# A change to a kernel

A Trainium2 kernel in Tile for eight cores. Each change is traced through the code before it is run; then its result is given, and at the end why.

## The inputs

From the reference program:

~~~python
kernel_name = 'mk_flamingo_gated_d1_seqx_r4_eba8a0'
~~~

The reference program's inputs, by name, type and shape, before any split over the cores:

~~~text
x: bfloat16 [2, 1024, 256]
ctx_1024: bfloat16 [2, 77, 256]
g_xattn: bfloat16 [1]
g_ffn: bfloat16 [1]
L0_xattn_Wq: bfloat16 [256, 256]
L0_xattn_bq: bfloat16 [256]
L0_xattn_Wk: bfloat16 [256, 256]
L0_xattn_bk: bfloat16 [256]
L0_xattn_Wv: bfloat16 [256, 256]
L0_xattn_bv: bfloat16 [256]
L0_xattn_Wo: bfloat16 [256, 256]
L0_xattn_bo: bfloat16 [256]
L0_ffn_router_w: bfloat16 [256, 8]
L0_ffn_w_in: bfloat16 [8, 256, 256]
L0_ffn_b_in: bfloat16 [8, 256]
L0_ffn_w_out: bfloat16 [8, 256, 256]
L0_ffn_b_out: bfloat16 [8, 256]
~~~

## The kernel

This version passes the check below.

~~~python
from contextlib import ExitStack
from concourse import bass, mybir
from concourse.replica_groups import get_dma_mask_from_physical, logical_to_physical_core_id
from concourse.libnrt import CoreAddress
F32 = mybir.dt.float32
BF16 = mybir.dt.bfloat16
U32 = mybir.dt.uint32
ACTF = mybir.ActivationFunctionType
ALU = mybir.AluOpType
AX = mybir.AxisListType
P = 128
NT = 2
D = 256
KV = 77
NH = 16
NE = 8
EPS = 1e-5
def input_shard_spec():
    return {
        "x": ("core_a", ("core_b", "hbm"), None),
        "ctx_1024": ("core_a", None, None),
    }
class Ctx:
    pass
def kernel(tc, ins, outs):
    with ExitStack() as es:
        k = Ctx()
        k.tc, k.nc, k.ins = tc, tc.nc, ins
        k.out = outs[0]
        k.const = es.enter_context(tc.sbuf_pool(name="const", bufs=1))
        k.work = es.enter_context(tc.sbuf_pool(name="work", bufs=2))
        k.ps1 = es.enter_context(tc.psum_pool(name="ps1", bufs=8))
        es.enter_context(tc.manual_schedule())
        k.es = es
        body(k)
def body(k):
    nc, ins, const, ps1 = k.nc, k.ins, k.const, k.ps1
    ident = const.tile([P, P], BF16, name="ident")
    nc.vector.memset(ident[:], 0.0)
    nc.gpsimd.affine_select(out=ident[:], in_=ident[:], compare_op=ALU.not_equal, fill=1.0,
                            base=0, pattern=[[-1, P]], channel_multiplier=1)
    k.ident = ident
    brow = const.tile([P, P], BF16, name="brow")
    nc.vector.memset(brow[:], 0.0)
    k.wz = const.tile([P, 512], BF16, name="wz")
    nc.vector.memset(k.wz[:], 1.0)
    k.nhalf = const.tile([P, 1], F32, name="nhalf")
    nc.vector.memset(k.nhalf[:], -0.5)
    edum = const.tile([P, 1], F32, name="edum")
    nc.vector.memset(edum[:], 0.0)
    x = ins["x"]
    x_sb = [const.tile([P, D], BF16, name=f"x_sb{t}") for t in range(NT)]
    k.x_sb = x_sb
    ctx_sb = const.tile([KV, D], BF16, name="ctx_sb")
    wn = {nm: const.tile([P, 2, D], BF16, name=f"n_{nm}") for nm in ("Wq", "Wk", "Wv", "Wo")}
    def load_w(eng, nm):
        eng.dma_start(out=wn[nm][:], in_=ins["L0_xattn_" + nm][:, :].rearrange("(c p) d -> p c d", p=P))
    nc.sync.dma_start(out=x_sb[0][:], in_=x[0, 0:P])
    load_w(nc.scalar, "Wk")
    nc.sync.dma_start(out=ctx_sb[:], in_=ins["ctx_1024"][0])
    load_w(nc.sync, "Wq")
    nc.sync.dma_start(out=x_sb[1][:], in_=x[0, P:2 * P])
    nc.scalar.activation(out=edum[:], in_=edum[:], func=ACTF.Exp)
    for r0, nm in ((0, "L0_xattn_bq"), (4, "L0_xattn_bk")):
        nc.gpsimd.dma_start(out=brow[r0:r0 + 4, :].rearrange("c (i r) -> c i r", i=4)[:, :, 0:16],
                            in_=ins[nm][:].rearrange("(c i r) -> c i r", c=4, i=4))
    load_w(nc.sync, "Wv")
    g_sb = const.tile([P, 2], BF16, name="g_sb")
    nc.sync.dma_start(out=g_sb[:, 0:1], in_=ins["g_xattn"][:].partition_broadcast(P))
    nc.sync.dma_start(out=g_sb[:, 1:2], in_=ins["g_ffn"][:].partition_broadcast(P))
    load_w(nc.sync, "Wo")
    bv_row = const.tile([1, D], BF16, name="bv_row")
    nc.sync.dma_start(out=bv_row[:], in_=ins["L0_xattn_bv"][:].unsqueeze(0))
    bo_bc = const.tile([P, D], BF16, name="bo_bc")
    nc.sync.dma_start(out=bo_bc[:], in_=ins["L0_xattn_bo"][:].partition_broadcast(P))
    k.bin_sb = bin_sb = const.tile([P, P], BF16, name="bin_sb")
    nc.gpsimd.memset(bin_sb[:], 0.0)
    nc.sync.dma_start(out=bin_sb[0:16, :], in_=ins["L0_ffn_b_in"][:, :].flatten().rearrange("(a p) -> a p", p=P))
    k.rw_sb = const.tile([P, 2, NE], BF16, name="rw_sb")
    nc.sync.dma_start(out=k.rw_sb[:], in_=ins["L0_ffn_router_w"][:, :].rearrange("(c p) e -> p c e", p=P), allow_slow_non_contiguous=True)
    k.bout_sb = const.tile([P, D], BF16, name="bout_sb")
    nc.vector.memset(k.bout_sb[:], 0.0)
    nc.sync.dma_start(out=k.bout_sb[0:NE, :], in_=ins["L0_ffn_b_out"][:, :])
    k.win = const.tile([P, NE, 2, D], BF16, name="win")
    k.wout = const.tile([P, NE, 2, D], BF16, name="wout")
    for nm, dst in (("L0_ffn_w_in", k.win), ("L0_ffn_w_out", k.wout)):
        for e0 in (0, 4):
            nc.sync.dma_start(out=dst[:, e0:e0 + 4], in_=ins[nm][e0:e0 + 4].rearrange("e (c p) h -> p e c h", p=P))
    wkT = const.tile([P, 2, NH, 32], BF16, name="wkT")
    wqT = const.tile([P, 2, NH, 32], BF16, name="wqT")
    nc.vector.memset(wkT[:], 0.0)
    nc.vector.memset(wqT[:], 0.0)
    k.m_pad = [[const.tile([P, P], BF16, name=f"m_pad{t}{f}") for f in range(2)] for t in range(NT)]
    k.p_pad = [const.tile([P, P], BF16, name=f"p_pad{t}") for t in range(NT)]
    vaug = const.tile([KV, NH, 17], BF16, name="vaug")
    nc.gpsimd.memset(vaug[:, :, 16:17], 1.0)
    k.vaug = vaug
    k.pb = const.tile([P, NE, NT, P], BF16, name="pb")
    k.hT = const.tile([P, 2, NT, P], BF16, name="hT")
    k.top2 = [const.tile([P, NE], F32, name=f"top2{t}") for t in range(NT)]
    for t in range(NT):
        nc.gpsimd.memset(k.top2[t][:], -3.0e38)
    tg = const.tile([P, 2], F32, name="tg")
    k.tg = tg
    def transpose_w(nm):
        ps = ps1.tile([P, 2, D], BF16, name=f"tp_{nm}", tag="s")
        for ic in range(2):
            for ob in range(2):
                nc.tensor.transpose(ps[:, ic, ob * P:(ob + 1) * P], wn[nm][:, ob, ic * P:(ic + 1) * P], ident[:])
        return ps
    def warm(n, w=512):
        d = ps1.tile([P, 512], F32, name="warm", tag="s")
        for _ in range(n):
            nc.tensor.matmul(d[:, 0:w], lhsT=k.wz[:, 0:P], rhs=k.wz[:, 0:w], start=True, stop=True)
    k.warm = warm
    heads = lambda ap: ap.rearrange("p c (h r) -> p c h r", r=16)
    xn = [const.tile([P, D], BF16, name=f"xn{t}") for t in range(NT)]
    xnT = [const.tile([P, 2, P], BF16, name=f"xnT{t}") for t in range(NT)]
    k.qT = [const.tile([P, 4, P], BF16, name=f"qT{t}") for t in range(NT)]
    def x_tr(t):
        xps = ps1.tile([P, 2, P], F32, name="xps", tag="s")
        for ic in range(2):
            nc.tensor.matmul(xps[:, ic, :], lhsT=xn[t][:, ic * P:(ic + 1) * P], rhs=(st1 if t else st0).dg[:], start=True, stop=True)
        return xps
    def q_bias(t, rng=range(2)):
        out = []
        for c2 in rng:
            qps = ps1.tile([P, 2, P], F32, name="qps", tag="s")
            nc.tensor.matmul(qps[:], lhsT=brow[:], rhs=ident[:, 2 * c2:2 * c2 + 2].unsqueeze(2).to_broadcast([P, 2, P]), start=True, stop=False)
            out.append(qps)
        return out
    def q_mm(t, out):
        for c2 in range(2):
            for cc in range(2):
                c = 2 * c2 + cc
                for ic in range(2):
                    nc.tensor.matmul(out[c2][:, cc, :], lhsT=wqT[:, ic, 4 * c:4 * c + 4, :], rhs=xnT[t][:, ic, :],
                                     start=(ic == 0 and (t, c2) == (0, 0)), stop=(ic == 1 if (t, c2) == (0, 0) else cc == 1 and ic == 1))
    def q_copy(copy, t, c2, qps):
        copy(out=k.qT[t][:, 2 * c2:2 * c2 + 2], in_=qps[c2][:])
    warm(4)
    warm(1, 256)
    kw = transpose_w("Wk")
    st0 = ln_stats(k, x_sb[0][:], None, None, xn[0])
    ind = const.tile([P, 32], BF16, name="ind")
    with nc.allow_low_precision(reason="0/1 sums"):
        nc.vector.tensor_reduce(out=ind[:], in_=ident[:].rearrange("p (i r) -> p r i", i=4),
                                axis=AX.X, op=ALU.add, negate=True)
    k.ind = ind
    for t in range(NT):
        for f in range(2):
            nc.gpsimd.memset(k.m_pad[t][f][:], 0.0)
    cps = ps1.tile([P, 2, KV + 3], BF16, name="cps", tag="s")
    for ic in range(2):
        nc.tensor.transpose(cps[:, ic, 0:KV], ctx_sb[:, ic * P:(ic + 1) * P], ident[0:KV, 0:KV])
    nc.scalar.copy(out=wkT[:, :, :, 0:16], in_=heads(kw[:]))
    qw = transpose_w("Wq")
    ln_diag(k, st0)
    ctxT = const.tile([P, 2, KV], BF16, name="ctxT")
    nc.scalar.copy(out=ctxT[:], in_=cps[:, :, 0:KV])
    xp0 = x_tr(0)
    bps = ps1.tile([P, 8], BF16, name="bps", tag="s")
    nc.tensor.transpose(bps[:], brow[0:8, :], ident[0:8, 0:8])
    nc.scalar.copy(out=wqT[:, :, :, 0:16], in_=heads(qw[:]))
    bcol = const.tile([P, 8], F32, name="bcol")
    st1 = ln_stats(k, x_sb[1][:], None, lambda: nc.vector.tensor_copy(out=bcol[:], in_=bps[:]), xn[1])
    for t in range(NT):
        nc.gpsimd.memset(k.p_pad[t][:], 0.0)
    nc.scalar.copy(out=xnT[0][:], in_=xp0[:])
    kps = ps1.tile([P, 4, KV], F32, name="kps", tag="s")
    for c in range(4):
        for ic in range(2):
            nc.tensor.matmul(kps[:, c, :], lhsT=wkT[:, ic, 4 * c:4 * c + 4, :], rhs=ctxT[:, ic, :], start=(ic == 0), stop=(ic == 1))
    kT = const.tile([P, 4, KV], BF16, name="kT")
    k.kT = kT
    nc.vector.tensor_tensor(out=kT[:], in0=kps[:], in1=bcol[:, 4:8].unsqueeze(2).to_broadcast([P, 4, KV]), op=ALU.add)
    q0 = [ps1.tile([P, 2, P], F32, name="qps", tag="s")] + q_bias(0, (1,))
    nc.scalar.activation(out=tg[:], in_=g_sb[:], func=ACTF.Tanh)
    k.every = [const.tile([P, 8, D], BF16, name=f"every{t}") for t in range(NT)]
    k.cc = k.es.enter_context(k.tc.collective(replica_groups=[list(range(8))], shared_outs=[e[:] for e in k.every], sems=2 * NT))
    q_mm(0, q0)
    vw = transpose_w("Wv")
    ln_diag(k, st1)
    nc.vector.tensor_tensor(out=k.qT[0][:, 0:2], in0=q0[0][:], in1=bcol[:, 0:2].unsqueeze(2).to_broadcast([P, 2, P]), op=ALU.add)
    q_copy(nc.scalar.copy, 0, 1, q0)
    xp1 = x_tr(1)
    nc.scalar.copy(out=xnT[1][:], in_=xp1[:])
    A = [Ctx(), Ctx()]
    att_s(k, A, 0, range(4))
    q1 = q_bias(1)
    wvT = const.tile([P, 2, D], BF16, name="wvT")
    nc.scalar.copy(out=wvT[:], in_=vw[:])
    att_max(k, A, 0, 0)
    att_max(k, A, 0, 1)
    q_mm(1, q1)
    q_copy(nc.scalar.copy, 1, 0, q1)
    q_copy(nc.scalar.copy, 1, 1, q1)
    bo_s = const.tile([P, D], BF16, name="bo_s")
    nc.gpsimd.tensor_scalar(out=bo_s[:], in0=bo_bc[:], scalar1=tg[:, 0:1], scalar2=0.0, op0=ALU.mult, op1=ALU.add)
    k.bo_s = bo_s
    vps = ps1.tile([KV, D], F32, name="vps", tag="s")
    nc.tensor.matmul(vps[:], lhsT=k.wz[0:1, 0:KV], rhs=bv_row[:], start=True, stop=False)
    for ic in range(2):
        nc.tensor.matmul(vps[:], lhsT=ctxT[:, ic, :], rhs=wvT[:, ic, :], start=False, stop=(ic == 1))
    nc.scalar.copy(out=vaug[:, :, 0:16], in_=vps[:].rearrange("p (h d) -> p h d", h=NH))
    att_max(k, A, 0, 2)
    att_mT(k, A, 0, 0)
    att_st_qk(k, A, 0, 0)
    att_s(k, A, 1, range(0, 2))
    att_st_max(k, A, 0, 0)
    att_max(k, A, 0, 3)
    att_max(k, A, 1, 0)
    att_mT(k, A, 0, 1)
    att_st_qk(k, A, 0, 1)
    att_s(k, A, 1, range(2, 4))
    att_st_max(k, A, 0, 1)
    att_max(k, A, 1, 1)
    att_max(k, A, 1, 2)
    att_mT(k, A, 1, 0)
    att_st(k, A, 1, 0)
    att_max(k, A, 1, 3)
    att_st_qk(k, A, 1, 1)
    att_mT(k, A, 1, 1)
    att_pv(k, A, 0)
    att_st_max(k, A, 1, 1)
    ow = transpose_w("Wo")
    k.woT = const.tile([P, 2, D], BF16, name="woT")
    nc.vector.tensor_scalar(out=k.woT[:], in0=ow[:], scalar1=tg[:, 0:1], scalar2=None, op0=ALU.mult)
    ibp = ps1.tile([P, 16], BF16, name="ibp", tag="s")
    nc.tensor.transpose(ibp[:], bin_sb[0:16, :], ident[0:16, 0:16])
    att_o1(k, A, 0, nc.vector.tensor_copy)
    att_res(k, A, 0)
    warm(1, 128)
    att_o2(k, A, 0)
    gdum = const.tile([P, 1], F32, name="gdum")
    nc.scalar.activation(out=gdum[:], in_=edum[:], func=ACTF.Gelu_apprx_tanh)
    for a in A:
        a.g = {}
        a.gt = {}
        a.ph = {}
        a.pys = {}
    for a in A:
        a.h = k.work.tile([P, D], BF16, name="h")
    po1 = att_po(k, A, 1)
    A[0].ls = ln_stats(k, A[0].pa[:], lambda: att_rec(k, A, 1, po1), None, A[0].h, now=False)
    att_x1(k, A, 0)
    att_on(k, A, 1, po1)
    A[0].ls.centre()
    k.bincol = const.tile([P, 16], F32, name="bincol")
    warm(1)
    warm(1, 128)
    att_res(k, A, 1)
    att_o1(k, A, 1, nc.scalar.copy)
    ln_diag(k, A[0].ls)
    nc.vector.tensor_copy(out=k.bincol[:], in_=ibp[:])
    moe_bias(k, A, (0,), 0)
    att_h(k, A, 0, nc.scalar.copy)
    moe_bias(k, A, (0,), 1)
    moe_bias(k, A, (0,), 2)
    att_o2(k, A, 1)
    lps0 = router_mm(k, A, 0)
    for e in range(4):
        if e > 2:
            moe_bias(k, A, (0,), e)
        moe_in(k, A, (0,), e)
    def r0a():
        router_max(k, A, 0, lps0)
    def r0b():
        router_nb(k, A, 0)
    A[1].ls = ln_stats(k, A[1].pa[:], r0a, r0b, A[1].h)
    router_top2(k, A, 0)
    router_rep(k, A, 0, lps0)
    router_th(k, A, 0, lps0)
    ln_diag(k, A[1].ls)
    router_mk(k, A, 0)
    moe_bias(k, A, (0,), 4)
    moe_in(k, A, (0,), 4)
    out_mm(k, A, 0, 0)
    att_h(k, A, 1, nc.scalar.copy, lambda: router_den(k, A, 0))
    out_mm(k, A, 0, 1)
    att_x1(k, A, 1)
    router_ex(k, A, 0)
    router_p(k, A, 0)
    out_mm(k, A, 0, 2)
    lps1 = router_mm(k, A, 1)
    moe_in(k, A, (0, 1), 5)
    router_max(k, A, 1, lps1)
    router_nb(k, A, 1)
    router_top2(k, A, 1)
    router_rep(k, A, 1, lps1)
    router_th(k, A, 1, lps1)
    post_acc(k, A, 0, 0)
    router_mk(k, A, 1)
    g6 = moe_in(k, A, (0, 1), 6, defer=True)
    pb_mm(k, A, 0, 4, nc.scalar.copy)
    g6()
    router_den(k, A, 1)
    router_ex(k, A, 1, lambda: post_acc(k, A, 0, 1), lambda: pre_w(k, A, 0, 4))
    post_acc(k, A, 0, 2)
    moe_in(k, A, (0, 1), 7)
    g10 = moe_in(k, A, (1,), 0, defer=True)
    g11 = moe_in(k, A, (1,), 1, defer=True)
    out_mm(k, A, 0, 3)
    router_p(k, A, 1, lambda: pre_w(k, A, 0, 5))
    g12 = moe_in(k, A, (1,), 2, defer=True)
    out_acc(k, A, 0, 4, start=True)
    g10()
    ptp0 = p_tr(k, A, 0)
    g13 = moe_in(k, A, (1,), 3, defer=True)
    pb_mm(k, A, 1, 4, nc.scalar.copy)
    g11()
    g12()
    g13()
    pre_w(k, A, 0, 6)
    out_acc(k, A, 0, 5)
    post_acc(k, A, 0, 3)
    out_acc(k, A, 0, 6)
    pre_w(k, A, 0, 7)
    nc.vector.tensor_copy(out=A[0].pT[:], in_=ptp0[:])
    out_mm(k, A, 1, 0)
    pre_w(k, A, 1, 7, nc.gpsimd)
    pre_w(k, A, 1, 6, nc.gpsimd)
    out_acc(k, A, 0, 7)
    k.nc.tensor.matmul(A[0].py[:], lhsT=A[0].pT[:], rhs=k.bout_sb[:], start=False, stop=True)
    pre_w(k, A, 1, 5)
    post_acc(k, A, 1, 0)
    final(k, A, 0, A[0].acc)
    gather(k, A[0].mine, 0)
    moe_bias(k, A, (1,), 4)
    moe_in(k, A, (1,), 4)
    out_acc(k, A, 1, 5, start=True)
    out_mm(k, A, 1, 1)
    post_acc(k, A, 1, 1)
    ptp1 = p_tr(k, A, 1)
    nc.scalar.copy(out=A[1].pT[:], in_=ptp1[:])
    out_mm(k, A, 1, 2)
    post_acc(k, A, 1, 2)
    out_acc(k, A, 1, 7)
    pre_w(k, A, 1, 4)
    out_mm(k, A, 1, 3)
    out_acc(k, A, 1, 6)
    bias_mm(k, A, 1)
    post_acc(k, A, 1, 3)
    out_acc(k, A, 1, 4, stop=True)
    final(k, A, 1, A[1].acc)
    gather(k, A[1].mine, 1)
def ln_stats(k, src, b1=None, b2=None, dst=None, now=True):
    nc, work = k.nc, k.work
    r = Ctx()
    st = work.tile([P, 6], F32, name="bst")
    mv = work.tile([P, 2], F32, name="mv")
    r.rs = work.tile([P, 1], F32, name="rs")
    nc.vector.bn_stats(out=st[:], in_=src)
    if b1 is not None:
        b1()
    nc.vector.bn_aggr(out=mv[:], in_=st[:])
    if b2 is not None:
        b2()
    ve = work.tile([P, 1], F32, name="ve")
    nc.vector.tensor_scalar(out=ve[:], in0=mv[:, 1:2], scalar1=EPS, scalar2=None, op0=ALU.add)
    nc.gpsimd.tensor_tensor(out=r.rs[:], in0=ve[:], in1=k.nhalf[:], op=ALU.pow)
    r.centre = lambda: nc.vector.tensor_scalar(out=dst[:], in0=src, scalar1=mv[:, 0:1], scalar2=None, op0=ALU.subtract)
    if now:
        r.centre()
    return r
def ln_diag(k, r):
    r.dg = k.work.tile([P, P], BF16, name="dg")
    k.nc.vector.tensor_scalar(out=r.dg[:], in0=k.ident[:], scalar1=r.rs[:], scalar2=None, op0=ALU.mult)
def att_s(k, A, t, rng):
    nc = k.nc
    a = A[t]
    if not hasattr(a, "s"):
        a.s = {}
    for i in rng:
        a.s[i] = k.ps1.tile([P, 4, KV], F32, name=f"s{i}", tag="s")
    for c in range(4):
        for i in rng:
            rows = slice(32 * i, 32 * i + 16)
            nc.tensor.matmul(a.s[i][:, c, :], lhsT=k.qT[t][rows, c, :], rhs=k.kT[rows, c, :], start=True, stop=True)
def att_max(k, A, t, i):
    nc = k.nc
    with nc.allow_low_precision(reason="true max rounded to bf16"):
        nc.vector.tensor_reduce(out=k.m_pad[t][i // 2][:, 32 * i:32 * i + 4], in_=A[t].s[i][:], axis=AX.X, op=ALU.max)
def att_mT(k, A, t, f):
    nc = k.nc
    a = A[t]
    mps = k.ps1.tile([P, P], BF16, name="mps", tag="s")
    nc.tensor.transpose(mps[:], k.m_pad[t][f][:], k.ident[:])
    if f == 0:
        a.mT = [k.work.tile([P, P], BF16, name=f"mT{j}") for j in range(2)]
    rows = slice(64 * f, 64 * f + 64)
    nc.vector.tensor_copy(out=a.mT[f][rows, :], in_=mps[rows, :])
def att_st_qk(k, A, t, f):
    nc = k.nc
    a = A[t]
    if f == 0:
        a.pt = [k.work.tile([KV, 4, P], BF16, name=f"pt{i}") for i in range(4)]
    ii = (2 * f, 2 * f + 1)
    a.sts = {i: k.ps1.tile([KV, 4, P], F32, name=f"st{i}", tag="s") for i in ii}
    for c in range(4):
        for i in ii:
            rows = slice(32 * i, 32 * i + 16)
            nc.tensor.matmul(a.sts[i][:, c, :], lhsT=k.kT[rows, c, :], rhs=k.qT[t][rows, c, :], start=(c == 0), stop=False)
def att_st_max(k, A, t, f):
    nc = k.nc
    a = A[t]
    for c in range(4):
        for i in a.sts:
            rows = slice(32 * i, 32 * i + 16)
            nc.tensor.matmul(a.sts[i][:, c, :], lhsT=k.ind[rows, c:c + 1].to_broadcast([16, KV]), rhs=a.mT[f][rows, :],
                             start=False, stop=(c == 3))
    for i, st in a.sts.items():
        nc.scalar.activation(out=a.pt[i][:], in_=st[:], func=ACTF.Exp, scale=0.25)
def att_st(k, A, t, f):
    att_st_qk(k, A, t, f)
    att_st_max(k, A, t, f)
def att_po(k, A, t):
    nc = k.nc
    po = k.ps1.tile([P, NH, 17], F32, name="po", tag="s")
    for i in range(4):
        for c in range(4):
            h = 4 * c + i
            nc.tensor.matmul(po[:, h, :], lhsT=A[t].pt[i][:, c, :], rhs=k.vaug[:, h, :], start=True, stop=True)
    return po
def att_rec(k, A, t, po):
    A[t].rec = k.work.tile([P, NH], F32, name="rec")
    k.nc.vector.reciprocal(out=A[t].rec[:], in_=po[:, :, 16])
def att_on(k, A, t, po):
    a = A[t]
    a.on = k.work.tile([P, D], BF16, name="on")
    k.nc.vector.tensor_tensor(out=a.on[:].rearrange("p (h d) -> p h d", h=NH), in0=po[:, :, 0:16],
                              in1=a.rec[:].unsqueeze(2).to_broadcast([P, NH, 16]), op=ALU.mult)
def att_pv(k, A, t):
    po = att_po(k, A, t)
    att_rec(k, A, t, po)
    att_on(k, A, t, po)
def att_o1(k, A, t, copy):
    nc = k.nc
    a = A[t]
    ops_ = k.ps1.tile([P, 2, P], BF16, name="ops", tag="s")
    for ic in range(2):
        nc.tensor.transpose(ops_[:, ic, :], a.on[:, ic * P:(ic + 1) * P], k.ident[:])
    a.oT = k.work.tile([P, 2, P], BF16, name="oT")
    copy(out=a.oT[:], in_=ops_[:])
def att_res(k, A, t):
    nc = k.nc
    a = A[t]
    a.pa = k.ps1.tile([P, D], F32, name="pa", tag="s")
    nc.tensor.matmul(a.pa[:], lhsT=k.ident[:], rhs=k.x_sb[t][:], start=True, stop=False)
    nc.tensor.matmul(a.pa[:], lhsT=k.ident[:], rhs=k.bo_s[:], start=False, stop=False)
def att_o2(k, A, t):
    nc = k.nc
    a = A[t]
    for ic in range(2):
        nc.tensor.matmul(a.pa[:], lhsT=a.oT[:, ic, :], rhs=k.woT[:, ic, :], start=False, stop=(ic == 1))
def att_x1(k, A, t):
    a = A[t]
    a.x1 = k.work.tile([P, D], F32, name="x1")
    k.nc.scalar.copy(out=a.x1[:], in_=a.pa[:])
def att_h(k, A, t, copy, before=None):
    nc = k.nc
    a = A[t]
    for ic in range(2):
        hps = k.ps1.tile([P, P], F32, name="hps", tag="s")
        nc.tensor.matmul(hps[:], lhsT=a.h[:, ic * P:(ic + 1) * P], rhs=a.ls.dg[:], start=True, stop=True)
        if ic and before:
            before()
        (nc.vector.tensor_copy if ic else copy)(out=k.hT[:, ic, t, :], in_=hps[:])
def router_mm(k, A, t):
    nc = k.nc
    lps = k.ps1.tile([P, NE], F32, name="lps", tag="s")
    for ic in range(2):
        nc.tensor.matmul(lps[:], lhsT=k.hT[:, ic, t, :], rhs=k.rw_sb[:, ic, :], start=(ic == 0), stop=(ic == 1))
    return lps
def router_max(k, A, t, lps):
    a = A[t]
    a.mx = k.work.tile([P, NE], F32, name="mx")
    k.nc.vector.max(out=a.mx[:], in_=lps[:])
def router_nb(k, A, t):
    a = A[t]
    a.nb = k.work.tile([P, 1], F32, name="nb")
    k.nc.vector.tensor_scalar(out=a.nb[:], in0=a.mx[:, 0:1], scalar1=-0.5, scalar2=None, op0=ALU.mult)
def router_th(k, A, t, lps):
    a = A[t]
    a.th = k.work.tile([P, NE], F32, name="th")
    k.nc.scalar.activation(out=a.th[:], in_=lps[:], func=ACTF.Tanh, scale=0.5, bias=a.nb[:])
def router_top2(k, A, t):
    k.nc.vector.tensor_copy(out=k.top2[t][:, 0:2], in_=A[t].mx[:, 0:2])
def router_rep(k, A, t, lps):
    A[t].rep = k.work.tile([P, NE], F32, name="rep")
    k.nc.vector.match_replace(out=A[t].rep[:], in_to_replace=k.top2[t][:], in_values=lps[:], imm_value=3.0e38)
def router_mk(k, A, t):
    A[t].mk = k.work.tile([P, NE], F32, name="mk")
    k.nc.vector.tensor_scalar(out=A[t].mk[:], in0=A[t].rep[:], scalar1=2.9e38, scalar2=k.tg[:, 1:2], op0=ALU.is_ge, op1=ALU.mult)
def router_den(k, A, t):
    a = A[t]
    a.den = k.work.tile([P, NE], F32, name="den")
    k.nc.vector.tensor_scalar(out=a.den[:], in0=a.th[:], scalar1=-1.0, scalar2=1.0, op0=ALU.mult, op1=ALU.add)
def router_ex(k, A, t, b1=None, b2=None):
    nc, work = k.nc, k.work
    a = A[t]
    den = a.den
    a.ex = work.tile([P, NE], F32, name="ex")
    a.sm = work.tile([P, 1], F32, name="sm")
    if b1:
        b1()
    nc.vector.reciprocal(out=den[:], in_=den[:])
    if b2:
        b2()
    nc.vector.scalar_tensor_tensor(out=a.ex[:], in0=a.th[:], scalar=1.0, in1=den[:], op0=ALU.add, op1=ALU.mult, accum_out=a.sm[:])
def router_p(k, A, t, b1=None):
    nc, work = k.nc, k.work
    a = A[t]
    rs = work.tile([P, 1], F32, name="rsm")
    nc.vector.reciprocal(out=rs[:], in_=a.sm[:])
    if b1:
        b1()
    a.p = work.tile([P, NE], F32, name="p32")
    nc.vector.scalar_tensor_tensor(out=k.p_pad[t][:, 0:NE], in0=a.ex[:], scalar=rs[:], in1=a.mk[:], op0=ALU.mult, op1=ALU.mult)
    nc.vector.scalar_tensor_tensor(out=a.p[:], in0=a.ex[:], scalar=rs[:], in1=a.mk[:], op0=ALU.mult, op1=ALU.mult)
def p_tr(k, A, t):
    nc = k.nc
    a = A[t]
    ptp = k.ps1.tile([P, P], BF16, name="ptp", tag="s")
    nc.tensor.transpose(ptp[:], k.p_pad[t][:], k.ident[:])
    a.pT = k.work.tile([P, P], BF16, name="pT")
    return ptp
def pb_mm(k, A, t, e0, copy):
    nc = k.nc
    pbp = k.ps1.tile([P, 4, P], F32, name="pbp", tag="s")
    for j in range(4):
        nc.tensor.matmul(pbp[:, j, :], lhsT=k.p_pad[t][:, e0 + j:e0 + j + 1].to_broadcast([P, P]), rhs=k.ident[:], start=True, stop=True)
    copy(out=k.pb[:, e0:e0 + 4, t, :], in_=pbp[:])
def bias_mm(k, A, t):
    k.nc.tensor.matmul(A[t].py[:], lhsT=A[t].pT[:], rhs=k.bout_sb[:], start=False, stop=False)
def moe_bias(k, A, ts, e):
    n = len(ts)
    A[ts[0]].ph[e] = ph = k.ps1.tile([P, 2, n * P], F32, name="ph", tag="s")
    k.nc.tensor.matmul(ph[:], lhsT=k.bin_sb[:], rhs=k.ident[:, 2 * e:2 * e + 2].unsqueeze(2).to_broadcast([P, 2, n * P]), start=True, stop=False)
def moe_in(k, A, ts, e, defer=False):
    nc = k.nc
    n = len(ts)
    ph = A[ts[0]].ph.get(e)
    biased = ph is not None
    if not biased:
        ph = k.ps1.tile([P, 2, n * P], F32, name="ph", tag="s")
    g = k.work.tile([P, 2, n, P], BF16, name=f"g{n}", bufs=10)
    for j, t in enumerate(ts):
        A[t].g[e] = g[:, :, j, :]
    for hc in range(2):
        for ic in range(2):
            nc.tensor.matmul(ph[:, hc], lhsT=k.win[:, e, ic, hc * P:(hc + 1) * P], rhs=k.hT[:, ic, ts[0]:ts[0] + n, :],
                             start=(not biased and ic == 0), stop=((hc == 1 or not biased) and ic == 1))
    def gelu():
        if biased:
            nc.scalar.activation(out=g[:].rearrange("p c t q -> p c (t q)"), in_=ph[:], func=ACTF.Gelu_apprx_tanh)
            return
        for hc in range(2):
            b = 2 * e + hc
            nc.scalar.activation(out=g[:, hc], in_=ph[:, hc], func=ACTF.Gelu_apprx_tanh, bias=k.bincol[:, b:b + 1])
    if defer:
        return gelu
    gelu()
def out_mm(k, A, t, e):
    nc = k.nc
    a = A[t]
    py = a.pys[e] = k.ps1.tile([P, D], F32, name="py", tag="s")
    for hc in range(2):
        nc.tensor.matmul(py[:], lhsT=a.g[e][:, hc, :], rhs=k.wout[:, e, hc, :], start=(hc == 0), stop=(hc == 1))
def post_acc(k, A, t, e, dst=None):
    a = A[t]
    src = a.x1
    if e > 0:
        src = a.acc
    else:
        a.acc = k.work.tile([P, D], F32, name="acc")
    k.nc.vector.scalar_tensor_tensor(out=(dst or a.acc)[:], in0=a.pys[e][:], scalar=a.p[:, e:e + 1], in1=src[:], op0=ALU.mult, op1=ALU.add)
def pre_w(k, A, t, e, eng=None):
    gm = k.work.tile([P, 2, P], BF16, name="gm", bufs=8)
    (eng or k.nc.vector).tensor_tensor(out=gm[:], in0=A[t].g[e], in1=k.pb[:, e, t, :].unsqueeze(1).to_broadcast([P, 2, P]), op=ALU.mult)
    A[t].g[e] = gm
def out_acc(k, A, t, e, start=False, stop=False):
    nc = k.nc
    a = A[t]
    if start:
        a.py = k.ps1.tile([P, D], F32, name="pya", tag="s")
    for hc in range(2):
        nc.tensor.matmul(a.py[:], lhsT=a.g[e][:, hc, :], rhs=k.wout[:, e, hc, :], start=(start and hc == 0), stop=(stop and hc == 1))
def final(k, A, t, other, dt=BF16):
    a = A[t]
    a.mine = k.work.tile([P, D], dt, name="fin" + str(t))
    k.nc.vector.tensor_tensor(out=a.mine[:], in0=a.py[:], in1=other[:], op=ALU.add)
def gather(k, mine, t):
    nc, tc, cc = k.nc, k.tc, k.cc
    ov = k.out[:, :, :].flatten_outer_dims().rearrange("(r t p) d -> t p r d", r=8, t=NT)
    every = k.every[t]
    for arm in tc.SwitchCoreId([mybir.EngineType.Pool, mybir.EngineType.SP]):
        rank = arm.logical % 8
        base = arm.logical - rank
        phys = [logical_to_physical_core_id(base + r, arm.node_id_4, trn_type="TRN2") for r in range(8)]
        if rank != 0:
            root = CoreAddress.from_physical(phys[0])
            cc.remote_dma(every[:, rank, :], mine[:], remote_sem=cc.sems[2 * t + rank // 4], pid=root.pnc, routing_id=root.rid,
                          dma_engine_mask=get_dma_mask_from_physical(phys[rank], phys[0]))
        else:
            nc.sync.dma_start(out=ov[t][:, 0, :], in_=mine[:])
            if t == 0:
                cc.wait_entry_barrier(synchronizes=[every[:]])
            for half, rs in enumerate(((1, 4), (4, 8))):
                total = sum(bin(get_dma_mask_from_physical(phys[r], phys[0])).count("1") for r in range(*rs))
                cc.wait_inc(cc.sems[2 * t + half], total, acquire=[every[:, slice(*rs), :]])
                nc.sync.dma_start(out=ov[t][:, slice(*rs), :], in_=every[:, slice(*rs), :])
~~~

## The check

Each version is built for the chip and then run in the instruction-level simulator with its race detector on. The run must end, and the outputs must be finite and agree with the reference within bounds. A version can fail by a data race, a semaphore race, a deadlock, NaN or inf, wrong values, a read of memory that it has not written, or a refusal by the build. The simulator fills memory that was never written with NaN and refuses most reads of bytes that still belong to an earlier tile. Tile gives a tile its slot at its first write; tiles of one tag take their slots in the order in which the code first writes them, while other ready work may be reordered; a deadlock over slots is found when the kernel is built.

## Change 1, to the kernel above

~~~diff
--- before.py
+++ after.py
@@ -29,7 +29,7 @@
         k.out = outs[0]
         k.const = es.enter_context(tc.sbuf_pool(name="const", bufs=1))
         k.work = es.enter_context(tc.sbuf_pool(name="work", bufs=2))
-        k.ps1 = es.enter_context(tc.psum_pool(name="ps1", bufs=8))
+        k.ps1 = Banks(es.enter_context(tc.psum_pool(name="ps1", bufs=1)))
         es.enter_context(tc.manual_schedule())
         k.es = es
         body(k)
@@ -276,74 +276,85 @@
     moe_bias(k, A, (0,), 4)
     moe_in(k, A, (0,), 4)
     out_mm(k, A, 0, 0)
+    out_mm(k, A, 0, 1)
     att_h(k, A, 1, nc.scalar.copy, lambda: router_den(k, A, 0))
-    out_mm(k, A, 0, 1)
+    out_mm(k, A, 0, 2)
     att_x1(k, A, 1)
+    out_mm(k, A, 0, 3)
+    lps1 = router_mm(k, A, 1)
     router_ex(k, A, 0)
-    router_p(k, A, 0)
-    out_mm(k, A, 0, 2)
-    lps1 = router_mm(k, A, 1)
+    router_max(k, A, 1, lps1)
+    def r1():
+        router_nb(k, A, 1)
+        router_top2(k, A, 1)
+    router_p(k, A, 0, r1, lambda: router_rep(k, A, 1, lps1))
+    router_th(k, A, 1, lps1)
     moe_in(k, A, (0, 1), 5)
-    router_max(k, A, 1, lps1)
-    router_nb(k, A, 1)
-    router_top2(k, A, 1)
-    router_rep(k, A, 1, lps1)
-    router_th(k, A, 1, lps1)
-    post_acc(k, A, 0, 0)
-    router_mk(k, A, 1)
+    k.ps1.plan("CDGHADBCEGHAFCEDG")
     g6 = moe_in(k, A, (0, 1), 6, defer=True)
     pb_mm(k, A, 0, 4, nc.scalar.copy)
     g6()
     router_den(k, A, 1)
-    router_ex(k, A, 1, lambda: post_acc(k, A, 0, 1), lambda: pre_w(k, A, 0, 4))
+    post_acc(k, A, 0, 0)
+    router_ex(k, A, 1, None, lambda: router_mk(k, A, 1))
+    post_acc(k, A, 0, 1)
+    moe_in(k, A, (0, 1), 7)
+    for e in range(2):
+        moe_bias(k, A, (1,), e)
+        moe_in(k, A, (1,), e)
+    g12 = moe_in(k, A, (1,), 2, defer=True)
+    router_p(k, A, 1, lambda: pre_w(k, A, 0, 4))
+    out_acc(k, A, 0, 4, start=True)
     post_acc(k, A, 0, 2)
-    moe_in(k, A, (0, 1), 7)
-    g10 = moe_in(k, A, (1,), 0, defer=True)
-    g11 = moe_in(k, A, (1,), 1, defer=True)
-    out_mm(k, A, 0, 3)
-    router_p(k, A, 1, lambda: pre_w(k, A, 0, 5))
-    g12 = moe_in(k, A, (1,), 2, defer=True)
-    out_acc(k, A, 0, 4, start=True)
-    g10()
+    pb_mm(k, A, 1, 4, nc.scalar.copy)
+    g12()
     ptp0 = p_tr(k, A, 0)
-    g13 = moe_in(k, A, (1,), 3, defer=True)
-    pb_mm(k, A, 1, 4, nc.scalar.copy)
-    g11()
-    g12()
-    g13()
-    pre_w(k, A, 0, 6)
+    pre_w(k, A, 0, 5)
     out_acc(k, A, 0, 5)
+    moe_in(k, A, (1,), 3)
     post_acc(k, A, 0, 3)
-    out_acc(k, A, 0, 6)
-    pre_w(k, A, 0, 7)
     nc.vector.tensor_copy(out=A[0].pT[:], in_=ptp0[:])
-    out_mm(k, A, 1, 0)
+    pre_w(k, A, 0, 6, nc.gpsimd)
+    pre_w(k, A, 0, 7, nc.gpsimd)
     pre_w(k, A, 1, 7, nc.gpsimd)
     pre_w(k, A, 1, 6, nc.gpsimd)
+    out_mm(k, A, 1, 0)
+    post_acc(k, A, 1, 0)
+    out_acc(k, A, 0, 6)
+    out_mm(k, A, 1, 1)
+    pre_w(k, A, 1, 5)
+    post_acc(k, A, 1, 1)
+    moe_in(k, A, (1,), 4)
     out_acc(k, A, 0, 7)
     k.nc.tensor.matmul(A[0].py[:], lhsT=A[0].pT[:], rhs=k.bout_sb[:], start=False, stop=True)
-    pre_w(k, A, 1, 5)
-    post_acc(k, A, 1, 0)
     final(k, A, 0, A[0].acc)
     gather(k, A[0].mine, 0)
-    moe_bias(k, A, (1,), 4)
-    moe_in(k, A, (1,), 4)
-    out_acc(k, A, 1, 5, start=True)
-    out_mm(k, A, 1, 1)
-    post_acc(k, A, 1, 1)
+    out_mm(k, A, 1, 2)
+    post_acc(k, A, 1, 2)
     ptp1 = p_tr(k, A, 1)
     nc.scalar.copy(out=A[1].pT[:], in_=ptp1[:])
-    out_mm(k, A, 1, 2)
-    post_acc(k, A, 1, 2)
-    out_acc(k, A, 1, 7)
+    out_acc(k, A, 1, 5, start=True)
     pre_w(k, A, 1, 4)
     out_mm(k, A, 1, 3)
+    post_acc(k, A, 1, 3)
+    bias_mm(k, A, 1)
+    out_acc(k, A, 1, 7)
     out_acc(k, A, 1, 6)
-    bias_mm(k, A, 1)
-    post_acc(k, A, 1, 3)
     out_acc(k, A, 1, 4, stop=True)
     final(k, A, 1, A[1].acc)
     gather(k, A[1].mine, 1)
+class Banks:
+    def __init__(self, pool):
+        self.pool = pool
+        self.queue = list(range(8))
+        self.planned = []
+    def plan(self, letters):
+        self.planned = [self.queue["ABCDEFGH".index(c)] for c in letters]
+    def tile(self, shape, dt, name, tag):
+        b = self.planned.pop(0) if self.planned else self.queue[0]
+        self.queue.remove(b)
+        self.queue.append(b)
+        return self.pool.tile(shape, dt, name=name, tag=f"{tag}{b}")
 def ln_stats(k, src, b1=None, b2=None, dst=None, now=True):
     nc, work = k.nc, k.work
     r = Ctx()
@@ -508,7 +519,7 @@
     if b2:
         b2()
     nc.vector.scalar_tensor_tensor(out=a.ex[:], in0=a.th[:], scalar=1.0, in1=den[:], op0=ALU.add, op1=ALU.mult, accum_out=a.sm[:])
-def router_p(k, A, t, b1=None):
+def router_p(k, A, t, b1=None, b2=None):
     nc, work = k.nc, k.work
     a = A[t]
     rs = work.tile([P, 1], F32, name="rsm")
@@ -517,6 +528,8 @@
         b1()
     a.p = work.tile([P, NE], F32, name="p32")
     nc.vector.scalar_tensor_tensor(out=k.p_pad[t][:, 0:NE], in0=a.ex[:], scalar=rs[:], in1=a.mk[:], op0=ALU.mult, op1=ALU.mult)
+    if b2:
+        b2()
     nc.vector.scalar_tensor_tensor(out=a.p[:], in0=a.ex[:], scalar=rs[:], in1=a.mk[:], op0=ALU.mult, op1=ALU.mult)
 def p_tr(k, A, t):
     nc = k.nc
~~~

### Trace

1. The hunks, in the diff's order.
 - `k.ps1` becomes `Banks(...)` around a PSUM pool with `bufs=1`. Every PSUM tile is touched; tag `s` becomes `s0`..`s7`.
 - The tail of `body`, from `out_mm(k, A, 0, 1)` on, is reordered. It gains a `plan` of 17 letters, biased expert inputs for t=1 e=0,1, and two more `pre_w` on GpSimd.
 - The class `Banks` is new: a queue of 0..7, with the used number moved to the back.
 - `router_p` gains a callback `b2`.

2. The interface of `Banks`. Every PSUM call passes a shape, a dtype, `name=` and `tag="s"`, and none passes `bufs`, so `tile(self, shape, dt, name, tag)` accepts all of them. Each tile fits 2 KiB: `po` is 16·17·4 = 1088 B, `kps` is 4·77·4 = 1232 B, and `ph` for two tiles is 2·256·4 = 2048 B. Eight tags of one bank each make eight banks. Space closes.

3. The rule of choice. While `planned` is empty, `b = self.queue[0]` followed by `remove` and `append` is plain round robin. Tile number n therefore sits in bank n mod 8 and must wait for the release of tile n-8. With the former single tag of 8 slots, a new tile could take any free slot. The question for each unplanned tile is whether tile n-8 can be released before the first write of tile n.

4. First trips, n from 0: the two warm tiles 0,1; `kw` 2; `cps` 3; `qw` 4; `xp0` 5; `bps` 6; `kps` 7; `q0` 8,9 (banks 0,1); `vw` 10 (bank 2, `kw` already copied); `xp1` 11; A[0].s0..s3 12..15 (banks 4..7); `q1` 16,17; `vps` 18; `mps` 19; st0, st1 20,21 (banks 4,5, after `att_max` 0 and 1). Each old tile has its reader earlier in the code.

5. A[1].s0 and s1 are 22,23, banks 6,7. Bank 7 holds A[0].s3, whose reader `att_max(k, A, 0, 3)` is written after `att_s(k, A, 1, range(0, 2))`. Is this a cycle? The reader is on VectorE and needs only `s[3]` (written long before) and `m_pad[0][1]`. The VectorE work in front of it is `att_max` 0,2 and the `mps` copy, whose transpose precedes the blocked matmul on TensorE. The wait can end, so this is no cycle by itself.

6. Middle trips: `mps` 24 (bank 0), st2, st3 25,26, A[1].s2, s3 27,28 (banks 3,4), `mps` 29, st0, st1 30,31 (banks 6,7), st2, st3 32,33, `mps` 34, `po` 35 (bank 3), `ow` 36 (bank 4), `ibp` 37 (bank 5), `ops_` 38 (bank 6), A[0].pa 39 (bank 7), warm 40, `po1` 41, warm 42,43 (banks 2,3), A[1].pa 44 (bank 4). All earlier tenants are read before these.

7. `ops_` of t=1 is 45, bank 5, over `ibp`, which is read later by `nc.vector.tensor_copy(out=k.bincol[:], in_=ibp[:])`. The VectorE work before that read is `att_on` of t=1, the centring and `ln_diag` of A[0]. None needs the new `ops_`. The wait can end.

8. Next: `moe_bias` e=0 is 46 (bank 6); `att_h` of t=0 is 47,48 (banks 7,0); bias e=1 is 49 (bank 1); bias e=2 is 50 (bank 2); `lps0` is 51 (bank 3). In `for e in range(4)`, e=0,1,2 have a bias tile and allocate nothing. At e=3, `if e > 2: moe_bias(k, A, (0,), e)` allocates 52, bank 4. Counted independently, after `att_res(k, A, 1)` come ops_, ph0, two hps, ph1, ph2, lps0, ph3: ph3 is the eighth. Bank 4 holds A[1].pa.

9. Who still reads A[1].pa? `A[1].ls = ln_stats(k, A[1].pa[:], ...)` reads it on VectorE after the loop. `att_x1(k, A, 1)`, that is `k.nc.scalar.copy(out=a.x1[:], in_=a.pa[:])`, reads it on ScalarE after `moe_in` e=4 and `att_h` of t=1.
 - On TensorE the bias matmul of ph3 waits for that release; behind it stand the e=3 and e=4 matmuls and those of `att_h` for t=1.
 - On ScalarE, before `att_x1` of t=1, come the Gelu of e=3, which reads ph3, the Gelu of e=4, and the copy of `hps`, which needs the blocked TensorE.
 The Trainium skill's PSUM page says that the ScalarE queue is strict FIFO, so in written order `att_x1` cannot pass the Gelu. The chain is ph3 → release of pa1 → `att_x1` 1 → Gelu 3 → ph3, a cycle.

10. Could a reordering break the cycle? `att_x1` of t=1 needs only pa1, complete after `att_o2(k, A, 1)`, and an `x1` slot (two exist). If the builder moved it ahead of Gelu 3, the cycle would vanish. The body runs under `tc.manual_schedule()`, whose name points to written order, but its definition is not printed. This is the one uncertainty.

11. The plan, supposing the build got there. Continuing: ph4 53 (bank 5), py0, py1 54,55 (banks 6,7), hps 56,57 (banks 0,1), py2, py3 58,59 (banks 2,3), lps1 60 (bank 4), ph5 61 (bank 5). The queue is then 6,7,0,1,2,3,4,5 for A..H.
 - C ph6 over hps; D pbp over hps; G ph7 over lps1 after `router_th`; H bias e=0 over ph5; A bias e=1 over py0 after `post_acc` 0; D ph e=2 over pbp; B `pya` over py1 after `post_acc` 1.
 - C pbp over ph6; E ptp0 over py2 after `post_acc` 2; G ph e=3 over ph7; H and A py 1,0 and 1,1 over the two biased inputs; F ph e=4 over py3 after `post_acc` 3.
 - C py 1,2 over pbp; E ptp1 over the copied ptp0; D `pya` over ph e=2 after `g12()`; G py 1,3 over ph e=3.
 All 17 letters are used, and each is free in code order.

12. Names in the tail. `r1` produces `nb` and fills `top2` before `router_th` and `router_rep`; `mx` precedes both. `router_mk` of t=1 runs in `router_ex`, before `router_p` of t=1 reads `mk`. `pre_w` 4..7 of t=0 follow `pb_mm` of t=0, and those of t=1 follow the second `pb_mm`. `pre_w` 1,4 follows `moe_in` e=4. Its GpSimd operands are all SBUF, which respects the PSUM ban. `g1` tiles are e=0..4 for each t, ten in all, matching `bufs=10`; `gm` has eight for eight.

13. Accumulation in the tail. A[0].py starts at `out_acc` 4 and stops at the `bout_sb` matmul. A[1].py starts at e=5 and stops at e=4, and `bias_mm` has pT by then. Each group alone owns its bank, so the `first_mm` clearing described by the skill hits no neighbour.

14. Weighing. Steps 5 and 7 are waits that end, and the planned tail closes. Step 8 gives the fixed bank 4 to ph3 while A[1].pa still has a ScalarE reader queued behind a consumer of ph3. In written order that is a deadlock over a slot, met by the build; only a hoist of `att_x1` under the unprinted schedule rule would avoid it. The forecast is a deadlock.

Verdict before the run: it deadlocks (chance of passing: 30 in 100).

### Result

The version deadlocked.

~~~text
concourse.bass_interp.DeadlockException: Deadlock detected!
Tile ph_586 (needed by I-587, InstMatmult from kernel.py::552) is waiting for a slot of tag 's4' of pool 'ps1' (bufs=1); all of that tag's slots are held by pa_540.
If the tiles on a line above must be live at the same time, raise bufs= for their tag or give some of them another tag.
Core 0, ins I-589, InstMatmult from kernel.py::565 deadlocked waiting for instruction I-587, InstMatmult from kernel.py::552 to start in instruction I-589
Core 0, ins I-590, InstMatmult from kernel.py::565 deadlocked waiting for instruction I-589, InstMatmult from kernel.py::565 to start in instruction I-590
Core 0, ins I-590, InstMatmult from kernel.py::565 deadlocked waiting for instruction I-587, InstMatmult from kernel.py::552 to start in instruction I-590
Core 0, ins I-591, InstMatmult from kernel.py::565 deadlocked waiting for instruction I-590, InstMatmult from kernel.py::565 to start in instruction I-591
Core 0, ins I-593, InstActivation from kernel.py::569 deadlocked waiting for instruction I-590, InstMatmult from kernel.py::565 to complete in instruction I-593
Core 0, ins I-593, InstActivation from kernel.py::569 deadlocked waiting for instruction I-592, InstMatmult from kernels/t
~~~

## Trying a fix

Steps 8 and 9 found this: ph_586 is ph3, tag s4 is bank 4, and pa_540 is A[1].pa. I-587 is the blocked bias matmul; Gelu I-593 waits behind it. The repair must write pa's ScalarE reader, `att_x1(k, A, 1)`, before ph3's Gelu.

~~~diff
--- before.py
+++ after.py
@@ -262,4 +262,5 @@
     for e in range(4):
         if e > 2:
+            att_x1(k, A, 1)
             moe_bias(k, A, (0,), e)
         moe_in(k, A, (0,), e)
@@ -280,5 +281,4 @@
     att_h(k, A, 1, nc.scalar.copy, lambda: router_den(k, A, 0))
     out_mm(k, A, 0, 2)
-    att_x1(k, A, 1)
     out_mm(k, A, 0, 3)
     lps1 = router_mm(k, A, 1)
~~~

The copy needs only `att_o2(k, A, 1)` and the second `x1` slot. The VectorE reads of pa, `bn_stats` and the centring, need nothing from ph3, so bank 4 comes free. No PSUM allocation moves, so the 17 letters keep their banks, and a recount of each planned tenant finds its last reader written earlier. The risk is a second fault behind the first, in the reordered tail; the recount makes that unlikely. Chance of passing: 88 in 100.

The patched version passed the check.

The run confirms that the moved copy breaks the cycle and that the planned tail builds and passes; the patched version was not run on a chip. It cures the fault and keeps all of `Banks` and the plan. It gives up the freedom to issue the Gelu of e=3 ahead of that copy. "The repair must write" is too strong: another free bank for ph3 would also serve, with the later rotation recounted.

## Why change 1 failed

A tag with `bufs=1` admits a new tile only after every reader of the old one, and an engine working in written order cannot bring forward a reader that stands behind work needing the new tile. The first half is in the message, the second in the code and the runs. Before the change, one tag with `bufs=8` let the new tile take any released slot while `pa` lived on.

On a chip. The build stops while the instructions are being ordered, so no program exists and nothing reaches a chip.

The trace in hindsight. Steps 8 and 9 decided it, and both hold. Step 10 left open whether `att_x1` could be hoisted ahead of the Gelu, because `tc.manual_schedule()` is not printed. The failing run shows that the builder did not do so; the patched version does it in the source.

Step 11's 17 letters lay behind the deadlock. The patched version allocates the same PSUM tiles in the same order, so its pass bears out that stretch, together with the tail order of steps 12 and 13. The trace named no second fault, and none appeared.

To carry over. When a shared PSUM tag is split into fixed one-slot banks by rotation, number the tiles, and for each tile n check that every access to the bank's previous tile (n-8 under plain rotation over eight banks) can finish without waiting, in its own engine's queue or for an operand, on work that needs tile n, directly or through another engine.
